# A change to a kernel

A Trainium2 kernel in raw Bass. Each change is traced through the code before it is run; then its result is given, and at the end why.

## The inputs

From the reference program:

~~~python
kernel_name = 'mk_prb_d1_jaxref_r8_c2dca7'
_drawn_inputs = setup_inputs
def setup_inputs(seed: int=0):
    np.random.seed(seed)
    _w = jnp.asarray
    def _L0_attn_setup():
        import math
        import jax, jax.numpy as jnp
        import numpy as np
        B, S, D, H = (1, 256, 256, 16)
        HD = D // H
        SCALE = HD ** (-0.5)
        EPS = 1e-05
        def _layernorm(y, w, b):
            mu = jnp.mean(y, -1, keepdims=True)
            var = jnp.mean((y - mu) ** 2, -1, keepdims=True)
            return (y - mu) * jax.lax.rsqrt(var + EPS) * w + b
        key = jax.random.key(seed)
        ks = jax.random.split(key, 8)
        std = D ** (-0.5)
        return {'x': jax.random.normal(ks[0], (B, S, D), jnp.float32), 'wq': jax.random.normal(ks[1], (D, D), jnp.float32) * std, 'wk': jax.random.normal(ks[2], (D, D), jnp.float32) * std, 'wv': jax.random.normal(ks[3], (D, D), jnp.float32) * std, 'wg': jax.random.normal(ks[4], (D, D), jnp.float32) * std, 'wo': jax.random.normal(ks[5], (D, D), jnp.float32) * std, 'ln_w': jnp.ones((D,), jnp.float32), 'ln_b': jnp.zeros((D,), jnp.float32)}
    _L0_attn_in = _L0_attn_setup()
    def _L0_ffn_setup():
        import jax, jax.numpy as jnp
        import numpy as np
        B, S, H = (1, 64, 256)
        I = 192
        E = 32
        K = 4
        SCALE = 1.8
        key = jax.random.key(seed)
        ks = jax.random.split(key, 9)
        init = lambda k, shape: jax.random.normal(k, shape, jnp.float32) * (1.0 / np.sqrt(shape[-1]))
        return {'x': jax.random.normal(ks[0], (B, S, H), jnp.float32), 'router_w': init(ks[1], (E, H)), 'router_b': jnp.zeros((E,), jnp.float32), 'gate_w': init(ks[2], (E, I, H)), 'up_w': init(ks[3], (E, I, H)), 'down_w': init(ks[4], (E, H, I)), 'shared_gate_w': init(ks[5], (I, H)), 'shared_up_w': init(ks[6], (I, H)), 'shared_down_w': init(ks[7], (H, I))}
    _L0_ffn_in = _L0_ffn_setup()
    _d = {'L0_attn_x': _L0_attn_in['x'], 'L0_attn_wq': _L0_attn_in['wq'], 'L0_attn_wk': _L0_attn_in['wk'], 'L0_attn_wv': _L0_attn_in['wv'], 'L0_attn_wg': _L0_attn_in['wg'], 'L0_attn_wo': _L0_attn_in['wo'], 'L0_attn_ln_w': _L0_attn_in['ln_w'], 'L0_attn_ln_b': _L0_attn_in['ln_b'], 'L0_ffn_router_w': _L0_ffn_in['router_w'], 'L0_ffn_router_b': _L0_ffn_in['router_b'], 'L0_ffn_gate_w': _L0_ffn_in['gate_w'], 'L0_ffn_up_w': _L0_ffn_in['up_w'], 'L0_ffn_down_w': _L0_ffn_in['down_w'], 'L0_ffn_shared_gate_w': _L0_ffn_in['shared_gate_w'], 'L0_ffn_shared_up_w': _L0_ffn_in['shared_up_w'], 'L0_ffn_shared_down_w': _L0_ffn_in['shared_down_w']}
    _x0 = _d['L0_attn_x']
    _d['L0_attn_x'] = jax.random.normal(jax.random.fold_in(jax.random.key(seed), 1), (2, 512, 256), dtype=_x0.dtype)
    del _x0
    return _d
def setup_inputs(seed=0):
    import zlib
    import numpy as np
    out = dict(_drawn_inputs(seed))
    spreads = {'L0_attn_ln_w': (1.0, 0.2), 'L0_attn_ln_b': (0.0, 0.1), 'L0_ffn_router_b': (0.0, 0.1)}
    factors = {}
    for name, (base, spread) in spreads.items():
        noise = np.random.default_rng([zlib.crc32(name.encode()), seed]).standard_normal(out[name].shape)
        drawn = base * np.exp(spread * noise) if base else spread * noise
        out[name] = jnp.asarray(drawn.astype(out[name].dtype))
    for name, factor in factors.items():
        out[name] = (out[name] * factor).astype(out[name].dtype)
    return out
~~~

## The kernel

This version passes the check below. Parts that the changes do not touch are left out, as marked.

~~~python
from contextlib import ExitStack
import numpy as np
import concourse.bass as bass
from concourse import mybir
F32 = mybir.dt.float32
BF16 = mybir.dt.bfloat16
U32 = mybir.dt.uint32
I32 = mybir.dt.int32
ALU = mybir.AluOpType
ACT = mybir.ActivationFunctionType
AX_X = mybir.AxisListType.X
P = 128
BATCH, SEQ, D = 2, 512, 256
TOK = BATCH * SEQ
NT = TOK // P
CPB = SEQ // P
KT = D // P
H, HD = 16, 16
HG = P // HD
SCALE = HD ** -0.5
EPS = 1e-5
E, TOPK, I = 32, 4, 192
# ... lines 23 to 26 left out
NA = NT * TOPK
# ... lines 28 to 30 left out
PAIRS = E // 2
# ... lines 32 to 34 left out
SUB = 32
# ... lines 36 to 40 left out
MAX_O = (TOPK * (TOK - P) // SUB) // SUBS
NB = E + MAX_O
# ... lines 43 to 46 left out
T_RANK, T_INVERT, T_EXPERT = 1, 4, 5
# ... lines 48 to 50 left out
CT = 32
# ... lines 52 to 117 left out
def build(nc, x, consts, decay, w_router, w_qkvg, w_out, lnwb, rbias, w_exp, w_ovf2, w_shared, xn_rows, xnt_rows, y_rows, out):
    with ExitStack() as ctx:
        def sb(name, shape, dt=F32):
            return ctx.enter_context(nc.sbuf_tensor(name, shape, dt))
        def sem(name):
            return ctx.enter_context(nc.semaphore(name))
# ... lines 124 to 128 left out
        def early(*shape, dt=F32):
            n = int(np.prod(shape)) * mybir.dt.size(dt) // 4
            ap = arena[:, used[0]:used[0] + n]
            used[0] += n
            assert used[0] <= arena.shape[1]
            if dt != F32:
                ap = ap.bitcast(dt)
            if len(shape) == 2:
                ap = ap.rearrange("p (a b) -> p a b", a=shape[0])
            return ap
# ... lines 139 to 144 left out
        eid_row = sb("eid_row", [1, P + 1], I32)
# ... lines 146 to 156 left out
        mask = early(NT, E, dt=BF16)
        lt_bf = early(P, dt=BF16)
        ones_bf = early(P, dt=BF16)
        ranks = early(NT, E)
        spill = early(NT, E)
        over_i = early(E, dt=I32)
# ... lines 163 to 173 left out
        inv = early(2 * NB)
# ... lines 175 to 178 left out
        eid = early(1)
# ... lines 180 to 183 left out
        st = early(H * P)
# ... lines 185 to 189 left out
        qd = early(2, KT * P)
# ... lines 191 to 194 left out
        var = early(NT)
        newton = early(NT)
        half_v = early(NT)
        gate = early(3, D)
        ktok = early(D)
        state = early(KT * P)
# ... lines 201 to 207 stand in the diff
        yT = early(KT * P)
        zT = early(KT * P)
        xg_mem = sb("xg_mem", [P, RING * D])
        xg = xg_mem[:, :].rearrange("p (a b) -> p a b", a=RING)
        pos_hot = xg_mem[:, :].bitcast(BF16).rearrange("p (a b) -> p a b", a=NA)
# ... lines 213 to 220 left out
        blk_code = h_mem[:, 0:NA * NB].bitcast(BF16).rearrange("p (a b) -> p a b", a=NA)
# ... lines 222 to 234 left out
        gidx = sb("gidx", [P, 1], U32)
        sidx = sb("sidx", [P, 1], U32)
# ... lines 237 to 244 stand in the diff
        c_in = sem("c_in")
        r_in = sem("r_in")
# ... lines 247 to 256 left out
        lg_sb = sem("lg_sb")
        qk_ps = sem("qk_ps")
        qk_sb = sem("qk_sb")
        q_ready = sem("q_ready")
# ... lines 261 to 266 stand in the diff
        xnt_in = sem("xnt_in")
        ws_in = sem("ws_in")
# ... lines 269 to 274 left out
        sc_sb = sem("sc_sb")
        kt_ps = sem("kt_ps")
        kt_sb = sem("kt_sb")
        pr_ps = sem("pr_ps")
        st_sb = sem("st_sb")
        y_ps = sem("y_ps")
        yn_sb = sem("yn_sb")
        z_sb = sem("z_sb")
        trb_ps = sem("trb_ps")
        trb_sb = sem("trb_sb")
        o_ps = sem("o_ps")
        res_sb = sem("res_sb")
# ... lines 287 to 296 left out
        rank_sb = sem("rank_sb")
        hot_sb = sem("hot_sb")
        inv_ps = sem("inv_ps")
        inv_sb = sem("inv_sb")
        eid_ps = sem("eid_ps")
        eid_in = sem("eid_in")
        eid_sb = sem("eid_sb")
# ... lines 304 to 343 left out
        def states_before(t):
            return sum(1 for u in range(t) if u % CPB < CPB - 1)
        def need(eng, semaphore, value):
            if not isinstance(value, int) or value > 0:
                eng.wait_ge(semaphore, value)
# ... lines 349 to 361 left out
        def _(sp):
# ... lines 363 to 371 left out
            for half in range(2):
                s = slice(half * NT // 2, (half + 1) * NT // 2)
                sp.wait_ge(xn_done, (half + 1) * NT // 2)
                sp.dma_start(xn_rows.rearrange("(t p) d -> p t d", p=P)[:, s, :], xn[:, s, :]).then_inc(xn_out, 16)
            sp.wait_ge(xnT_sb, NT // 2)
            sp.dma_start(xnt_rows, xnT[:, :, :].rearrange("p g n -> p (g n)")).then_inc(xnt_out, 16)
            def pairs_in(p, n):
                sp.dma_start(w_mem[:, p * PW:(p + n) * PW], w_exp[:, p * PW:(p + n) * PW]).then_inc(we_in[p + n - 1], 16)
            def overflow_in(first, signal):
                for j in range(SUBS):
                    e = sp.value_load(eid_row[0:1, bass.ds(first + j, 1)], min_val=0, max_val=E - 1)
                    sp.dma_start(o_mem[I2:P, j * OW + XW:(j + 1) * OW], w_ovf2[bass.ds(e * I2, I2), :]).then_inc(signal, 16)
            for p in range(0, EARLY, BATCH_IN):
                pairs_in(p, BATCH_IN)
            sp.wait_ge(xn_out, 32)
# ... lines 387 to 392 stand in the diff
                    sp.wait_ge(res_sb, NT)
                sp.wait_ge(we_in[p - 2 if p > EARLY else p - 1], 16)
                pairs_in(p, 1)
            sp.wait_ge(we_in[PAIRS - 1], 16)
            sp.dma_start(ws_mem[:, :], w_shared).then_inc(ws_in, 16)
# ... lines 398 to 400 left out
            sp.wait_ge(xt_ps, len(X_ORDER))
            sp.dma_start(xg_mem[:, :], xnt_rows).then_inc(xnt_in, 16)
            def later(q):
                sp.wait_ge(l_idx, q + 1)
# ... lines 405 to 410 left out
            for t in range(NT):
                sp.dma_start(back[:, t], y_v[t]).then_inc(back_in[t], 16)
            for t in TOTAL_ORDER:
                sp.wait_ge(tot_sb[t], sum(n == t for pair in DVE_PARTS for n, _, _ in pair) + (t in POOL_TILES))
                sp.dma_start(out_v[:, t, :], x_sb[:, t, :]).then_inc(out_done, 16)
            sp.wait_ge(out_done, 16 * NT)
        @block.scalar
        def _(act):
# ... lines 419 to 422 left out
            act.dma_start(rb[:, :], rbias.partition_broadcast(P)).then_inc(r_in, 16)
            def take_features(u):
# ... lines 425 to 442 stand in the diff
                nc.scalar.copy(xbT[:, p % 2, :], ps_xt[p % 2][:, :]).then_inc(xt_sb, 1)
            def take_overflow_tokens(j):
                act.wait_ge(xt_ps, X_AT["O", j] + 1)
                nc.scalar.copy(xbO, ps_ot[:, 0:KT * P]).then_inc(xt_sb, 1)
            def gate_unit(n):
                act.wait_ge(gu_ps, n + 1)
                gu, c = ps_gu[n % 2], slice(2 * P, 3 * P)
                nc.scalar.activation(silA[:, n % 2, :], gu[:, 0:P], ACT.Silu).then_inc(sil_sb, 1)
                nc.scalar.activation(silC[0:I2, n % 2, :], gu[I2:P, c], ACT.Silu).then_inc(sil_sb, 1)
            def gate_overflow(signal):
                nc.scalar.activation(silO[:, 0:P], ps_og[:, 0:P], ACT.Silu).then_inc(signal, 1)
                nc.scalar.activation(silO[:, P:I], ps_og[:, 2 * P + I2:MB], ACT.Silu).then_inc(signal, 1)
# ... lines 455 to 462 left out
            def copies(s, half):
                for b, base in enumerate(O_BASE):
# ... lines 465 to 467 left out
                    for j in range(SUBS):
                        if when[j] == (s, half):
                            if b == 0 and j == 0:
                                act.wait_ge(eid_sb, 1)
                                for p in range(PAIRS):
# ... lines 473 to 511 stand in the diff
                    take_transposed(NT - 1)
            def later(q):
                act.wait_ge(l_xt, q + 1)
                nc.scalar.copy(xbO, ps_ot[:, 0:KT * P]).then_inc(l_xb, 1)
# ... lines 516 to 529 left out
            for n in POOL_TILES:
                act.wait_ge(back_in[n], 16)
                for k in range(TOPK):
                    a = n * TOPK + k
                    nc.scalar.activation(back[:, n, k, :], back[:, n, k, :], ACT.Copy,
                                         scale=rw[:, a:a + 1]).then_inc(wtd_sb, 1)
        @block.gpsimd
        def _(pool):
            steps = [0]
            def step(ins):
                steps[0] += 1
                ins.then_inc(pool_seq, 1)
                pool.wait_ge(pool_seq, steps[0])
# ... lines 543 to 579 left out
            def spread_values(t):
                pool.wait_ge(vg_sb, 2 * (t + 1))
                if t >= 2:
                    pool.wait_ge(y_ps, t - 1)
                for par in range(2):
                    nc.gpsimd.tensor_copy(
                        vz[:, t % 2, :].rearrange("p (h c) -> p h c", c=2 * CT)[:, :, par * 3 * HD:par * 3 * HD + HD],
                        v[:, t % 2, :].rearrange("p (h d) -> p h d", d=2 * HD)[:, :, par * HD:(par + 1) * HD]
                    ).then_inc(vz_sb, 1)
            nc.gpsimd.memset(ones_bf[:, :], 1.0).then_inc(ones_sb, 1)
            pool.wait_ge(c_in, 16)
            nc.gpsimd.memset(ones_e[:, :], 1.0)
# ... lines 592 to 601 stand in the diff
                    for k in range(3 * (t - T_EXPERT), min(3 * (t - T_EXPERT) + 3, RING)):
                        gather(k)
# ... lines 604 to 623 left out
            for i, n in enumerate(POOL_TILES):
                pool.wait_ge(sadd_sb, n + 1)
                for k in range(TOPK):
                    pool.wait_ge(wtd_sb, TOPK * i + k + 1)
                    ins = nc.gpsimd.tensor_tensor(x_sb[:, n, :], x_sb[:, n, :], back[:, n, k, :], ALU.add)
# ... lines 629 to 633 left out
        def _(dve):
            steps = [0]
            def step(ins):
                steps[0] += 1
                ins.then_inc(dve_step, 1)
                dve.wait_ge(dve_step, steps[0])
            def inverse_sqrt(y, variance, v, a, h, between=()):
# ... lines 641 to 686 left out
            def take_logits():
                dve.wait_ge(lg_ps, NT)
                dve.wait_ge(r_in, 32)
                ins = nc.vector.tensor_tensor(logits[:, :, :], ps_po[:, 0:NT * E].rearrange("p (t e) -> p t e", t=NT),
                                              rb[:, :].unsqueeze(1).broadcast_to([P, NT, E]), ALU.add)
                ins.then_inc(lg_sb, 1)
            def choose_experts():
# ... lines 694 to 700 left out
                nc.vector.tensor_tensor(ex[:, :, :], top[:, :, 0:TOPK], top[:, :, 0:1].broadcast_to([P, NT, TOPK]),
                                        ALU.subtract).then_inc(soft_in, 1)
# ... lines 703 to 706 left out
                with nc.allow_low_precision(reason="the sums are 0 or 1"):
                    nc.vector.tensor_reduce(mask[:, :, :], chosen[:, :, :].rearrange("p (t k) e -> p t e k", k=TOPK),
                                            AX_X, ALU.add).then_inc(mask_sb, 1)
            def weigh_choices():
                dve.wait_ge(soft_ex, 1)
                step(nc.vector.reduce_sum(exs[:, :], ex[:, :, :], AX_X))
                step(nc.vector.reciprocal(exs[:, :], exs[:, :]))
                nc.vector.scalar_tensor_tensor(rw[:, :].rearrange("p (t k) -> p t k", k=TOPK), ex[:, :, :], RSCALE,
# ... lines 715 to 725 stand in the diff
                step(nc.vector.tensor_scalar(over_i[:, :], over_i[:, :], SUB.bit_length() - 1, None,
                                             ALU.logical_shift_right))
                step(nc.vector.tensor_copy(nsub[:, :], over_i[:, :]))
# ... lines 729 to 747 left out
            def one_hot_positions():
                nc.vector.tensor_tensor(pos_hot[:, :, :], cst[:, C_IO:C_IO + P].unsqueeze(1).broadcast_to([P, NA, P]),
                                        pos_f[:, :].unsqueeze(2).broadcast_to([P, NA, P]), ALU.is_equal)
            def one_hot_blocks():
                step(nc.vector.tensor_tensor(blk_hot[:, :, :], cst[:, C_IO:C_IO + NB].unsqueeze(1).broadcast_to([P, NA, NB]),
                                             blk_f[:, :].unsqueeze(2).broadcast_to([P, NA, NB]), ALU.is_equal))
                nc.vector.tensor_tensor(blk_code[:, :, 0:NB], blk_hot[:, :, :],
                                        cst[:, C_TK:C_TK + NA].unsqueeze(2).broadcast_to([P, NA, NB]), ALU.mult)
                nc.vector.tensor_scalar(blk_code[:, :, NB:2 * NB], blk_hot[:, :, :], cst[:, C_PI:C_PI + 1], None,
# ... lines 757 to 763 stand in the diff
                                        ALU.is_equal, ALU.mult)
                step(nc.vector.tensor_scalar(code_f[:, :], inv[:, 0:NB], float(P), float(-P), ALU.mult, ALU.add))
                step(nc.vector.tensor_tensor(code_f[:, :], code_f[:, :], unused[:, :], ALU.add))
# ... lines 767 to 773 left out
                step(nc.vector.tensor_scalar(le[:, :], ends[:, :], cst[:, C_PI:C_PI + 1], None, ALU.is_le))
                step(nc.vector.reduce_sum(eid[:, :], le[:, :], AX_X))
# ... lines 776 to 794 stand in the diff
                dve.wait_ge(pr_ps, states_before(t) + 1)
                first = t % CPB == 0
                to = state if first else pmask
                ins = nc.vector.tensor_tensor(to[:, :].rearrange("p (g n) -> p g n", g=KT),
                                              ps_po[:, 0:KT * P].rearrange("p (g n) -> p g n", g=KT),
                                              cst[:, C_BM:C_BM + P].unsqueeze(1).broadcast_to([P, KT, P]), ALU.mult)
                if first:
                    ins.then_inc(st_sb, 1)
                    return
                step(ins)
                for g in range(KT):
                    s = slice(g * P, (g + 1) * P)
                    last = nc.vector.scalar_tensor_tensor(state[:, s], state[:, s], cst[:, C_GC + g:C_GC + g + 1],
                                                          pmask[:, s], ALU.mult, ALU.add)
                last.then_inc(st_sb, 1)
# ... lines 810 to 824 stand in the diff
                need(dve, dn_ps, 2 * (p - 1))
                nc.vector.tensor_tensor(hA[:, n % 4, :], silA[:, n % 2, :], gu[:, P:2 * P], ALU.mult).then_inc(h_sb, 1)
                half = slice(0, I2) if n % 2 == 0 else slice(I2, P)
                nc.vector.tensor_tensor(hC[half, p % 2, :], silC[0:I2, n % 2, :], gu[0:I2, c], ALU.mult).then_inc(h_sb, 1)
# ... lines 829 to 832 left out
            def multiply_overflow(signal):
                nc.vector.tensor_tensor(hO[:, 0:P], silO[:, 0:P], ps_og[:, P:2 * P], ALU.mult).then_inc(signal, 1)
                nc.vector.tensor_tensor(hO[:, P:I], silO[:, P:I], ps_og[:, 2 * P:2 * P + I2], ALU.mult).then_inc(signal, 1)
            def results(s):
                for j in range(2):
                    dve.wait_ge(dn_ps, 2 * s + j + 1)
                    take_result(Y_AT["P", 2 * s + j], ps_dn[j])
            def overflow_result(j):
# ... lines 841 to 847 stand in the diff
                if s - 2 in O_BASE and s < PAIRS:
                    overflow_result(O_BASE.index(s - 2))
                if s < PAIRS:
# ... lines 851 to 858 left out
                    multiply_overflow(oh_sb)
# ... lines 860 to 902 stand in the diff
                nc.vector.tensor_copy(gidx[:, 0:1], codes[:, bass.ds(E + STATIC_O + q, 1), 0])
# ... lines 904 to 907 left out
                nc.vector.tensor_copy(ysb[:, 0, :], ps_og[:, 0:D]).then_inc(l_y, 1)
# ... lines 909 to 912 left out
            def shared_hidden(i):
# ... lines 914 to 916 left out
                for j in range(2):
                    half, c = slice(j * I2, (j + 1) * I2), slice(j * P, (j + 1) * P)
# ... lines 919 to 929 left out
            for pair in DVE_PARTS:
# ... lines 931 to 933 left out
                for k in range(TOPK):
                    for n, lo, hi in pair:
# ... lines 936 to 941 left out
                        ins = nc.vector.scalar_tensor_tensor(x_sb[:, n, lo:hi], back[:, n, k, lo:hi], rw[:, a:a + 1],
# ... lines 943 to 950 left out
        def _(pe):
# ... lines 952 to 967 left out
            def router_logits(t):
# ... lines 969 to 972 left out
                for g in range(KT):
                    last = nc.tensor.matmul(ps_po[:, t * E:(t + 1) * E], xnT[:, g, t * P:(t + 1) * P], wr[:, g, :],
                                            start=(g == 0), stop=(g == KT - 1))
                last.then_inc(lg_ps, 1)
# ... lines 977 to 997 stand in the diff
                return xnT[:, g, t * P:(t + 1) * P]
# ... lines 999 to 1004 stand in the diff
                        last = nc.tensor.matmul(ps_qk[:, m * P:(m + 1) * P], wqkvg[:, g, m * P:(m + 1) * P],
                                                tokens(g, t), start=(g == 0), stop=(g == KT - 1))
                last.then_inc(qk_ps, 1)
            def project_vg(t):
                if t >= 1:
                    pe.wait_ge(vg_sb, 2 * t)
                for g in range(KT):
# ... lines 1012 to 1073 stand in the diff
                for g in range(KT):
                    for par in range(2):
                        for r in range(HG // 2):
                            s = 4 * r + 2 * g + par
                            h = head_of_slot(s)
                            last = nc.tensor.matmul(ps_y[CT * r:CT * (r + 1), g * P:(g + 1) * P],
                                                    vz[:, t % 2, h * CT:(h + 1) * CT], st[:, s * P:(s + 1) * P],
                                                    start=(g == 0 and par == 0 and t % CPB == 0),
                                                    stop=(par == 1), skip_group_check=True)
                last.then_inc(y_ps, 1)
            def transpose_outputs(t):
                pe.wait_ge(yt_sb, t + 1)
                for g in range(KT):
                    last = nc.tensor.transpose(ps_y[:, D + g * P:D + (g + 1) * P], yT[:, g * P:(g + 1) * P], ident)
# ... lines 1088 to 1103 stand in the diff
                last.then_inc(o_ps, 1)
            def transpose_pair(p):
                for j in range(2):
                    k = AT["P", 2 * p + j]
                    pe.wait_ge(tok_in[k % RING], 16 * (k // RING + 1))
                if p >= 2:
                    pe.wait_ge(xt_sb, X_AT["P", 2 * (p - 2)] + 1)
                for j in range(2):
                    k = AT["P", 2 * p + j]
                    for g in range(KT):
                        last = nc.tensor.transpose(ps_xt[p % 2][:, (2 * g + j) * P:(2 * g + j + 1) * P],
                                                   xg[:, k % RING, g * P:(g + 1) * P], ident)
                last.then_inc(xt_ps, 1)
# ... lines 1117 to 1120 left out
            def gate_up(n):
                p, j = n // 2, n % 2
                pe.wait_ge(xt_sb, X_AT["P", 2 * p] + 1)
                need(pe, h_sb, 2 * (n - 1))
                if j == 0:
                    pe.wait_ge(we_in[landed_with(p)], 16)
                w = pair_weights(p)
                for m in range(3):
                    for g in range(KT):
                        o = j * EW + g * MB + m * P
                        last = nc.tensor.matmul(ps_gu[j][:, m * P:(m + 1) * P], w[:, o:o + P],
                                                xbT[:, p % 2, (2 * g + j) * P:(2 * g + j + 1) * P],
                                                start=(g == 0), stop=(g == KT - 1))
                last.then_inc(gu_ps, 1)
            def down(p):
# ... lines 1136 to 1143 left out
                for j in range(2):
                    rows = slice(j * I2, (j + 1) * I2)
                    nc.tensor.matmul(ps_dn[j][:, 0:D], hC[rows, p % 2, :], w2[rows],
                                     start=False, stop=True).then_inc(dn_ps, 1)
            def overflow_gate_up():
                for g in range(KT):
                    for j in range(SUBS):
                        rows = slice(SUB * j, SUB * (j + 1))
                        o = j * OW + g * MB
                        last = nc.tensor.matmul(ps_og[rows, 0:MB], xbO[:, g * P + SUB * j:g * P + SUB * (j + 1)],
                                                o_mem[:, o:o + MB], start=(g == 0), stop=(g == KT - 1),
                                                skip_group_check=True)
# ... lines 1156 to 1160 left out
            def overflow_down():
                for j in range(SUBS):
                    rows = slice(SUB * j, SUB * (j + 1))
                    nc.tensor.matmul(ps_og[rows, 0:D], hTO[:, SUB * j:SUB * (j + 1)],
                                     o_mem[:, j * OW + KT * MB:j * OW + XW], start=True, stop=False, skip_group_check=True)
                for j in range(SUBS):
                    rows = slice(SUB * j, SUB * (j + 1))
                    last = nc.tensor.matmul(ps_og[rows, 0:D], hTO[I2:P, P + SUB * j:P + SUB * (j + 1)],
                                            o_mem[I2:P, j * OW + XW:(j + 1) * OW], start=False, stop=True,
                                            skip_group_check=True)
# ... lines 1171 to 1177 stand in the diff
                pe.wait_ge(wo_in[j], 16 * SUBS)
                overflow_gate_up().then_inc(og_ps, 1)
            def transpose_hidden(j):
                pe.wait_ge(oh_sb, 2 * (j + 1))
                transpose_overflow_hidden().then_inc(oht_ps, 1)
            def down_overflow(j):
# ... lines 1184 to 1195 stand in the diff
                    down_overflow(O_BASE.index(s - 2))
                if s in O_BASE:
                    k = AT["O", O_BASE.index(s)]
                    pe.wait_ge(tok_in[k % RING], 16 * (k // RING + 1))
                    pe.wait_ge(res_sb, NT)
# ... lines 1201 to 1211 stand in the diff
                if s == 1:
                    transpose_back(NT - 1)
# ... lines 1214 to 1226 left out
                for t in range(m * NT // 4, (m + 1) * NT // 4):
                    router_logits(t)
# ... lines 1229 to 1262 stand in the diff
            def later(q):
                pe.wait_ge(l_tok, 16 * (q + 1))
# ... lines 1265 to 1288 left out
            def shared_down(i):
# ... lines 1290 to 1296 left out
                for j in range(2):
                    rows = slice(j * I2, (j + 1) * I2)
# ... lines 1299 to 1359 left out
~~~

## The check

Each version is built for the chip and then run in the instruction-level simulator with its race detector on. The run must end, and the outputs must be finite and agree with the reference within bounds. A version can fail by a data race, a semaphore race, a deadlock, NaN or inf, wrong values, a read of memory that it has not written, or a refusal by the build. The simulator fills memory that was never written with NaN and refuses most reads of bytes that still belong to an earlier tile.

## Change 1, to the kernel above

~~~diff
--- before.py
+++ after.py
@@ -201,7 +201,9 @@
         pmask = early(KT * P)
         ystats = early(6)
         ymv = early(2)
-        yrstd = early(1)
+        yrstd = early(2)
+        shift_y = early(2)
+        ytok = early(2, D)
         yn = early(2, D)
         z1 = early(D)
         z = early(2, D)
@@ -237,8 +239,8 @@
         back = w_early[:, 0:NA * D].rearrange("p (t k d) -> p t k d", t=NT, k=TOPK)
         bank = [ctx.enter_context(nc.psum_tensor(f"bank{i}", [P, 512], F32)) for i in range(8)]
         ps_tr, ps_qk, ps_vg, ps_sg, ps_s0, ps_s1, ps_y, ps_po = bank
-        ps_s = [ps_s0, ps_s1]
-        ps_xt, ps_gu, ps_dn, ps_og, ps_ot = [ps_qk, ps_vg], [ps_sg, ps_s0], [ps_s1, ps_y], ps_tr, ps_po
+        ps_s = [ps_s0, ps_s1, ps_sg, ps_tr]
+        ps_xt, ps_gu, ps_dn, ps_og, ps_ot = [ps_qk, ps_vg], [ps_s0, ps_s1], [ps_sg, ps_tr], ps_y, ps_po
         ps_sa, ps_sc = ps_xt, ps_gu
         ident = cst[:, C_ID:C_ID + P]
         x_in = [sem(f"x_in{i}") for i in range(NT // 2)]
@@ -261,6 +263,8 @@
         vz_sb = sem("vz_sb")
         yt_sb = sem("yt_sb")
         yt_ps = sem("yt_ps")
+        ytok_sb = sem("ytok_sb")
+        nm_sb = sem("nm_sb")
         vg_ps = sem("vg_ps")
         vg_sb = sem("vg_sb")
         xnt_out = sem("xnt_out")
@@ -387,6 +391,7 @@
             sp.wait_ge(eid_sb, 1)
             sp.wait_ge(qk_ps, NT)
             sp.wait_ge(vg_ps, NT)
+            sp.wait_ge(kt_ps, states_before(NT))
             sp.wait_ge(xnt_out, 16)
             for p in range(EARLY, PAIRS):
                 if p == EARLY + 3:
@@ -425,18 +430,30 @@
                 act.wait_ge(xnT_ps, u + 1)
                 nc.scalar.copy(xnT[:, :, 2 * u * P:2 * (u + 1) * P],
                                ps_s[u % 2][:, :].rearrange("p (g n) -> p g n", g=KT)).then_inc(xnT_sb, 1)
-            def take_projections(t):
+            def take_queries_keys(t):
                 act.wait_ge(qk_ps, t + 1)
                 nc.scalar.copy(qk[:, t % 2, :], ps_qk[:, :]).then_inc(qk_sb, 1)
+            def take_values_gate(t):
                 act.wait_ge(vg_ps, t + 1)
                 nc.scalar.copy(v[:, t % 2, :], ps_vg[:, 0:D]).then_inc(vg_sb, 1)
+                if t >= 3:
+                    act.wait_ge(z_sb, t - 2)
                 nc.scalar.activation(gate[:, t % 3, :], ps_vg[:, D:2 * D], ACT.Silu).then_inc(vg_sb, 1)
             def take_transposed(t):
                 act.wait_ge(trb_ps, t + 1)
-                nc.scalar.copy(zT[:, :], ps_tr[:, 2 * P:4 * P]).then_inc(trb_sb, 1)
+                nc.scalar.copy(zT[:, :], ps_po[:, D:2 * D]).then_inc(trb_sb, 1)
             def take_outputs(t):
                 act.wait_ge(y_ps, t + 1)
                 nc.scalar.copy(yT[:, :], ps_y[:, 0:D]).then_inc(yt_sb, 1)
+            def take_output_tokens(t):
+                act.wait_ge(yt_ps, t + 1)
+                nc.scalar.copy(ytok[:, t % 2, :], ps_y[:, D:2 * D]).then_inc(ytok_sb, 1)
+            def normalise_output(t):
+                act.wait_ge(nm_sb, t + 1)
+                if t >= 2:
+                    act.wait_ge(z_sb, t - 1)
+                nc.scalar.activation(yn[:, t % 2, :], ytok[:, t % 2, :], ACT.Identity, scale=yrstd[:, t % 2:t % 2 + 1],
+                                     bias=shift_y[:, t % 2:t % 2 + 1]).then_inc(yn_sb, 1)
             def take_pair_tokens(p):
                 act.wait_ge(xt_ps, X_AT["P", 2 * p] + 1)
                 need(act, gu_ps, 2 * (p - 1))
@@ -473,39 +490,51 @@
                                     act.wait_ge(we_in[landed_with(p)], 16)
                             copy_static(b, j)
             def expert_step(s):
-                if s + 1 < PAIRS:
+                if 0 < s < PAIRS - 1:
                     take_pair_tokens(s + 1)
                 if s - 2 in O_BASE:
                     act.wait_ge(oht_ps, O_BASE.index(s - 2) + 1)
                     take_overflow_hidden().then_inc(oht_sb, 1)
-                if 0 < s < PAIRS:
+                if s < PAIRS:
                     gate_unit(2 * s)
+                if s == 0:
+                    take_output_tokens(NT - 1)
+                    take_transposed(NT - 2)
                 if s in O_BASE:
                     take_overflow_tokens(O_BASE.index(s))
                 copies(s, 0)
                 if s < PAIRS:
                     gate_unit(2 * s + 1)
+                if s == 0:
+                    normalise_output(NT - 1)
                 copies(s, 1)
                 if s - 1 in O_BASE:
                     act.wait_ge(og_ps, O_BASE.index(s - 1) + 1)
                     gate_overflow(osil_sb)
             take_features(0)
-            take_projections(0)
+            take_queries_keys(0)
+            take_values_gate(0)
             for u in range(1, NT // 2):
                 take_features(u)
             for t in range(NT):
+                if t >= 1:
+                    take_output_tokens(t - 1)
                 if t + 1 < NT:
-                    take_projections(t + 1)
-                if t == NT - 1:
+                    take_queries_keys(t + 1)
+                else:
                     take_pair_tokens(0)
+                if t >= 2:
+                    take_transposed(t - 2)
                 if t >= 1:
-                    take_transposed(t - 1)
-                if t == NT - 1:
-                    gate_unit(0)
+                    normalise_output(t - 1)
+                if t + 1 < NT:
+                    take_values_gate(t + 1)
+                else:
+                    take_pair_tokens(1)
+                take_outputs(t)
                 if t == 0:
                     act.wait_ge(soft_in, 1)
                     nc.scalar.activation(ex[:, :, :], ex[:, :, :], ACT.Exp).then_inc(soft_ex, 1)
-                take_outputs(t)
             for s in range(PAIRS + 1):
                 expert_step(s)
                 if s == 1:
@@ -592,10 +621,11 @@
             nc.gpsimd.tensor_copy(lt_bf[:, :], cst[:, C_LT:C_LT + P]).then_inc(pool_cst, 1)
             step(nc.gpsimd.memset(vz[:, :, :], 0.0))
             mask_queries(0)
+            spread_values(0)
             for t in range(NT):
-                spread_values(t)
                 if t + 1 < NT:
                     mask_queries(t + 1)
+                    spread_values(t + 1)
                 if t >= 1:
                     gate_output(t - 1)
                 if t >= T_EXPERT:
@@ -715,11 +745,11 @@
                                                exs[:, :].unsqueeze(2).broadcast_to([P, NT, TOPK]), ALU.mult, ALU.mult)
             def take_ranks():
                 dve.wait_ge(rank_ps, 1)
-                r = ps_y[:, D:2 * D].rearrange("p (t e) -> p t e", t=NT)
+                r = ps_qk[:, D:2 * D].rearrange("p (t e) -> p t e", t=NT)
                 nc.vector.tensor_tensor(ranks[:, :, :], r, cst[:, C_EB:C_EB + E].unsqueeze(1).broadcast_to([P, NT, E]),
                                         ALU.add)
                 nc.vector.tensor_scalar(spill[:, :, :], r, float(P), None, ALU.is_ge)
-                nc.vector.tensor_scalar(over_i[:, :], ps_y[:, 0:E], float(P), float(SUB - 1 - P), ALU.max, ALU.add
+                nc.vector.tensor_scalar(over_i[:, :], ps_qk[:, 0:E], float(P), float(SUB - 1 - P), ALU.max, ALU.add
                                         ).then_inc(rank_sb, 1)
             def assign_slots():
                 dve.wait_ge(rank_sb, 1)
@@ -757,7 +787,7 @@
                                         ALU.mult).then_inc(hot_sb, 1)
             def take_inverse():
                 dve.wait_ge(inv_ps, 1)
-                nc.vector.tensor_copy(inv[:, :], ps_y[:, D:D + 2 * NB]).then_inc(inv_sb, 1)
+                nc.vector.tensor_copy(inv[:, :], ps_qk[:, 0:2 * NB]).then_inc(inv_sb, 1)
             def make_codes():
                 dve.wait_ge(inv_sb, 1)
                 nc.vector.tensor_scalar(unused[:, :], inv[:, 0:NB], 0.0, cst[:, C_FILL:C_FILL + 1],
@@ -776,19 +806,19 @@
                 nc.vector.tensor_scalar(eid[:, :], eid[:, :], float(E - 1), None, ALU.min).then_inc(eid_in, 1)
             def take_block_experts():
                 dve.wait_ge(eid_ps, 1)
-                nc.vector.tensor_copy(eid_row[:, 0:P], ps_y[0:1, D:D + P]).then_inc(eid_sb, 1)
+                nc.vector.tensor_copy(eid_row[:, 0:P], ps_qk[0:1, 0:P]).then_inc(eid_sb, 1)
             def decay_scores(t, r):
                 dve.wait_ge(sc_ps, 4 * t + r + 1)
                 if t == 0 and r == 0:
                     dve.wait_ge(d_in, 16)
                     dve.wait_ge(xn_out, 32)
                     dve.wait_ge(xnT_ps, NT // 2)
-                nc.vector.tensor_tensor(st[:, 4 * r * P:4 * (r + 1) * P], ps_s[r % 2][:, :],
+                nc.vector.tensor_tensor(st[:, 4 * r * P:4 * (r + 1) * P], ps_s[r][:, :],
                                         dec[:, 4 * r * P:4 * (r + 1) * P], ALU.mult).then_inc(sc_sb, 1)
             def decay_keys(t):
                 dve.wait_ge(kt_ps, states_before(t) + 1)
                 nc.vector.tensor_tensor(ktok[:, :].rearrange("p (h d) -> p h d", h=H),
-                                        ps_tr[:, 0:D].rearrange("p (h d) -> p h d", h=H),
+                                        ps_po[:, 0:D].rearrange("p (h d) -> p h d", h=H),
                                         cst[:, C_KD:C_KD + H].unsqueeze(2).broadcast_to([P, H, HD]),
                                         ALU.mult).then_inc(kt_sb, 1)
             def update_state(t):
@@ -810,15 +840,14 @@
             def add_residual(t):
                 dve.wait_ge(o_ps, t + 1)
                 nc.vector.tensor_tensor(x_sb[:, t, :], x_sb[:, t, :], ps_po[:, D:2 * D], ALU.add).then_inc(res_sb, 1)
-            def normalise_output(t, between=()):
-                dve.wait_ge(yt_ps, t + 1)
-                step(nc.vector.bn_stats(ystats[:, :], ps_y[:, D:2 * D]))
+            def output_moments(t):
+                s = slice(t % 2, t % 2 + 1)
+                dve.wait_ge(ytok_sb, t + 1)
+                step(nc.vector.bn_stats(ystats[:, :], ytok[:, t % 2, :]))
                 step(nc.vector.bn_aggr(ymv[:, :], ystats[:, :]))
-                inverse_sqrt(yrstd[:, :], ymv[:, 1:2], var[:, 0:1], newton[:, 0:1], half_v[:, 0:1], between)
-                if t >= 2:
-                    dve.wait_ge(z_sb, t - 1)
-                nc.vector.tensor_scalar(yn[:, t % 2, :], ps_y[:, D:2 * D], ymv[:, 0:1], yrstd[:, :],
-                                        ALU.subtract, ALU.mult).then_inc(yn_sb, 1)
+                inverse_sqrt(yrstd[:, s], ymv[:, 1:2], var[:, 0:1], newton[:, 0:1], half_v[:, 0:1])
+                nc.vector.scalar_tensor_tensor(shift_y[:, s], ymv[:, 0:1], -1.0, yrstd[:, s], ALU.mult, ALU.mult
+                                               ).then_inc(nm_sb, 1)
             def multiply_unit(n):
                 dve.wait_ge(sil_sb, 2 * (n + 1))
                 gu, p, c = ps_gu[n % 2], n // 2, slice(2 * P, 3 * P)
@@ -841,7 +870,7 @@
                 dve.wait_ge(od_ps, j + 1)
                 take_result(Y_AT["O", j], ps_og)
             def expert_step(s, middle=None):
-                if 0 < s < PAIRS:
+                if s < PAIRS:
                     multiply_unit(2 * s)
                 if middle:
                     middle()
@@ -860,43 +889,41 @@
                 if s - 2 in O_BASE and s == PAIRS:
                     overflow_result(O_BASE.index(s - 2))
             for t in range(NT):
-                decay_scores(t, 0)
-                decay_scores(t, 1)
+                for r in range(HG // 2):
+                    decay_scores(t, r)
+                if t == 0:
+                    take_logits()
+                if t % CPB > 0:
+                    update_state(t - 1)
+                if t >= 1:
+                    output_moments(t - 1)
+                if t == T_RANK:
+                    take_ranks()
+                    assign_slots()
+                if t == T_RANK + 1:
+                    weigh_choices()
+                    one_hot_positions()
+                if t == T_RANK + 2:
+                    one_hot_blocks()
+                if t == T_INVERT:
+                    take_inverse()
+                    make_codes()
+                if t == T_EXPERT:
+                    take_block_experts()
+                if t >= 2:
+                    add_residual(t - 2)
                 if t % CPB < CPB - 1:
                     decay_keys(t)
                 if t == 0:
-                    take_logits()
-                if t >= 1:
-                    normalise_output(t - 1)
-                decay_scores(t, 2)
-                decay_scores(t, 3)
-                if t == T_RANK:
-                    take_ranks()
-                if t == T_INVERT:
-                    take_inverse()
-                if t == T_EXPERT:
-                    take_block_experts()
-                if t == 0:
                     choose_experts()
-                if t % CPB < CPB - 1:
-                    update_state(t)
-                if t == T_RANK:
-                    assign_slots()
-                if t == T_RANK + 1:
-                    one_hot_positions()
-                if t == T_RANK + 2:
-                    one_hot_blocks()
-                if t + 1 == NT:
-                    multiply_unit(0)
-                if t == T_RANK:
-                    weigh_choices()
-                if t == T_INVERT:
-                    make_codes()
-                if t >= 1:
-                    add_residual(t - 1)
-            normalise_output(NT - 1)
+            def finish_attention(s):
+                if s == 0:
+                    output_moments(NT - 1)
+                    add_residual(NT - 2)
+                if s == 2:
+                    add_residual(NT - 1)
             for s in range(PAIRS + 1):
-                expert_step(s, (lambda: add_residual(NT - 1)) if s == 2 else None)
+                expert_step(s, lambda: finish_attention(s))
             def later(q):
                 for w in range(YRING):
                     dve.wait_ge(sent[w], 16 * SENT[w])
@@ -977,21 +1004,21 @@
             def route_ranks():
                 pe.wait_ge(pool_cst, 1)
                 pe.wait_ge(mask_sb, 1)
-                nc.tensor.matmul(ps_y[:, D:2 * D], lt_bf[:, :], mask[:, :, :].rearrange("p t e -> p (t e)"),
+                nc.tensor.matmul(ps_qk[:, D:2 * D], lt_bf[:, :], mask[:, :, :].rearrange("p t e -> p (t e)"),
                                  start=True, stop=False, skip_group_check=True)
                 for t in range(NT - 1):
                     after = NT - 1 - t
-                    nc.tensor.matmul(ps_y[:, D + (t + 1) * E:2 * D].rearrange("p (t e) -> p t e", e=E), ones_bf[:, :],
+                    nc.tensor.matmul(ps_qk[:, D + (t + 1) * E:2 * D].rearrange("p (t e) -> p t e", e=E), ones_bf[:, :],
                                      mask[:, t:t + 1, :].broadcast_to([P, after, E]),
                                      start=False, stop=True, skip_group_check=True)
                 for t in range(NT):
-                    last = nc.tensor.matmul(ps_y[:, 0:E], ones_bf[:, :], mask[:, t, :],
+                    last = nc.tensor.matmul(ps_qk[:, 0:E], ones_bf[:, :], mask[:, t, :],
                                             start=False, stop=(t == NT - 1), skip_group_check=True)
                 last.then_inc(rank_ps, 1)
             def route_inverse():
                 pe.wait_ge(hot_sb, 1)
                 for a in range(NA):
-                    last = nc.tensor.matmul(ps_y[:, D:D + 2 * NB], pos_hot[:, a, :], blk_code[:, a, :],
+                    last = nc.tensor.matmul(ps_qk[:, 0:2 * NB], pos_hot[:, a, :], blk_code[:, a, :],
                                             start=(a == 0), stop=(a == NA - 1))
                 last.then_inc(inv_ps, 1)
             def tokens(g, t):
@@ -999,6 +1026,12 @@
             def project_qk(t, between=lambda m: None):
                 if t >= 1:
                     pe.wait_ge(qk_sb, t)
+                if t == T_RANK + 2:
+                    pe.wait_ge(rank_sb, 1)
+                if t == T_INVERT + 2:
+                    pe.wait_ge(inv_sb, 1)
+                if t == T_EXPERT + 2:
+                    pe.wait_ge(eid_sb, 1)
                 for m in range(2 * KT):
                     between(m)
                     for g in range(KT):
@@ -1012,62 +1045,53 @@
                     last = nc.tensor.matmul(ps_vg[:, :], tokens(g, t), wqkvg[:, g, 2 * D:4 * D],
                                             start=(g == 0), stop=(g == KT - 1))
                 last.then_inc(vg_ps, 1)
-            def scores(t, half):
-                if half == 0:
-                    pe.wait_ge(q_ready, 3 * (t + 1))
-                if t + half > 0:
-                    pe.wait_ge(sc_sb, 4 * t + 2 * half)
+            def scores(t):
+                pe.wait_ge(q_ready, 3 * (t + 1))
+                if t >= 1:
+                    pe.wait_ge(sc_sb, 4 * t)
                 for g in range(KT):
-                    for b in range(2):
-                        rows = slice(CT * (2 * half + b), CT * (2 * half + b + 1))
+                    for r in range(HG // 2):
+                        rows = slice(CT * r, CT * (r + 1))
                         q = qeo[rows, t % 2, :].rearrange("p (a n) -> p a n", a=2)[:, :, g * P:(g + 1) * P]
-                        last = nc.tensor.matmul(ps_s[b][:, 2 * g * P:2 * (g + 1) * P],
+                        last = nc.tensor.matmul(ps_s[r][:, 2 * g * P:2 * (g + 1) * P],
                                                 qk[rows, t % 2, (KT + g) * P:(KT + g + 1) * P],
                                                 q, start=True, stop=True)
                         if g == KT - 1:
                             last.then_inc(sc_ps, 1)
             def transpose_keys(t):
+                if t == 0:
+                    pe.wait_ge(lg_sb, 1)
+                if t >= 2:
+                    pe.wait_ge(res_sb, t - 1)
+                need(pe, st_sb, states_before(t))
                 for g in range(KT):
-                    last = nc.tensor.transpose(ps_tr[:, g * P:(g + 1) * P],
+                    last = nc.tensor.transpose(ps_po[:, g * P:(g + 1) * P],
                                                qk[:, t % 2, (KT + g) * P:(KT + g + 1) * P], ident)
                 last.then_inc(kt_ps, 1)
             def route(t):
-                if t >= 1:
-                    pe.wait_ge(yn_sb, t)
+                pe.wait_ge(qk_sb, t + 2)
                 if t == T_RANK:
                     route_ranks()
                 if t == T_INVERT:
                     route_inverse()
                 if t == T_EXPERT:
                     pe.wait_ge(eid_in, 1)
-                    nc.tensor.matmul(ps_y[0:1, D:D + P], eid[:, :], ident[:, :], start=True, stop=True).then_inc(eid_ps, 1)
+                    nc.tensor.matmul(ps_qk[0:1, 0:P], eid[:, :], ident[:, :], start=True, stop=True).then_inc(eid_ps, 1)
+            def chunk_products(t):
+                pe.wait_ge(kt_sb, states_before(t) + 1)
+                pe.wait_ge(vg_sb, 2 * (t + 1))
+                for g in range(KT):
+                    last = nc.tensor.matmul(ps_po[:, g * P:(g + 1) * P], ktok[:, g * P:(g + 1) * P],
+                                            v[:, t % 2, g * P:(g + 1) * P], start=True, stop=True)
+                last.then_inc(pr_ps, 1)
             def from_state(t):
-                if t == T_RANK:
-                    pe.wait_ge(rank_sb, 1)
-                if t == T_INVERT:
-                    pe.wait_ge(inv_sb, 1)
-                if t == T_EXPERT:
-                    pe.wait_ge(eid_sb, 1)
+                need(pe, ytok_sb, t)
                 if t % CPB == 0:
                     return
                 pe.wait_ge(st_sb, states_before(t))
                 for g in range(KT):
-                    last = nc.tensor.matmul(ps_y[:, g * P:(g + 1) * P], state[:, g * P:(g + 1) * P],
-                                            qd[:, t % 2, g * P:(g + 1) * P], start=(g == 0), stop=False, skip_group_check=True)
-                if t % CPB < CPB - 1:
-                    last.then_inc(pr_ps, 1)
-            def chunk_products(t):
-                pe.wait_ge(kt_sb, states_before(t) + 1)
-                pe.wait_ge(vg_sb, 2 * (t + 1))
-                if t == 0:
-                    pe.wait_ge(lg_sb, 1)
-                if t >= 2:
-                    pe.wait_ge(res_sb, t - 1)
-                for g in range(KT):
-                    last = nc.tensor.matmul(ps_po[:, g * P:(g + 1) * P], ktok[:, g * P:(g + 1) * P],
-                                            v[:, t % 2, g * P:(g + 1) * P], start=True, stop=True)
-                if t % CPB == 0:
-                    last.then_inc(pr_ps, 1)
+                    nc.tensor.matmul(ps_y[:, g * P:(g + 1) * P], state[:, g * P:(g + 1) * P],
+                                     qd[:, t % 2, g * P:(g + 1) * P], start=(g == 0), stop=False, skip_group_check=True)
             def weigh_values(t):
                 pe.wait_ge(sc_sb, 4 * t + 4)
                 pe.wait_ge(vz_sb, 2 * (t + 1))
@@ -1088,16 +1112,15 @@
                 last.then_inc(yt_ps, 1)
             def transpose_back(t):
                 pe.wait_ge(z_sb, t + 1)
+                pe.wait_ge(st_sb, states_before(t + 2))
+                need(pe, res_sb, t)
                 for g in range(KT):
-                    last = nc.tensor.transpose(ps_tr[:, (2 + g) * P:(3 + g) * P], z[:, t % 2, g * P:(g + 1) * P], ident)
+                    last = nc.tensor.transpose(ps_po[:, D + g * P:D + (g + 1) * P], z[:, t % 2, g * P:(g + 1) * P], ident)
                 last.then_inc(trb_ps, 1)
             def project_out(t):
                 pe.wait_ge(trb_sb, t + 1)
                 if t == 0:
                     pe.wait_ge(w_in, 48)
-                pe.wait_ge(st_sb, states_before(min(t + 2, NT)))
-                if t >= 1:
-                    pe.wait_ge(res_sb, t)
                 o = ps_po[:, D:2 * D]
                 for g in range(KT):
                     last = nc.tensor.matmul(o, zT[:, g * P:(g + 1) * P], wo[:, g, :], start=(g == 0), stop=(g == KT - 1))
@@ -1171,7 +1194,7 @@
                 return last
             def gate_up_overflow(j):
                 pe.wait_ge(xt_sb, X_AT["O", j] + 1)
-                pe.wait_ge(trb_sb, NT)
+                pe.wait_ge(ytok_sb, NT)
                 if j >= 1:
                     pe.wait_ge(ys_sb, Y_AT["O", j - 1] + 1)
                 pe.wait_ge(ow_sb, SUBS * (j + 1))
@@ -1184,12 +1207,15 @@
                 pe.wait_ge(oht_sb, j + 1)
                 overflow_down().then_inc(od_ps, 1)
             def expert_step(s):
-                if s + 1 < PAIRS:
+                if 0 < s < PAIRS - 1:
                     transpose_pair(s + 1)
                 if s - 2 in O_BASE and s < PAIRS:
                     transpose_hidden(O_BASE.index(s - 2))
-                if 0 < s < PAIRS:
+                if s < PAIRS:
                     gate_up(2 * s)
+                if s == 0:
+                    transpose_outputs(NT - 1)
+                    transpose_back(NT - 2)
                 if s == 2:
                     project_out(NT - 1)
                 if s - 2 in O_BASE and s < PAIRS:
@@ -1201,11 +1227,11 @@
                     transpose_overflow(xg[:, k % RING, :]).then_inc(xt_ps, 1)
                 if s < PAIRS:
                     gate_up(2 * s + 1)
+                if s == 0:
+                    project_out(NT - 2)
                 if s - 1 in O_BASE[:-1]:
                     gate_up_overflow(O_BASE.index(s - 1))
                 if s >= 1:
-                    if s == 1:
-                        pe.wait_ge(yn_sb, NT)
                     down(s - 1)
                 if s - 1 == O_BASE[-1]:
                     gate_up_overflow(STATIC_O - 1)
@@ -1229,34 +1255,28 @@
             project_qk(1, some_logits)
             for t in range(NT):
                 more = t + 1 < NT
-                scores(t, 0)
+                scores(t)
+                if t % CPB > 0:
+                    chunk_products(t - 1)
                 if t >= 1:
                     transpose_outputs(t - 1)
+                if 1 <= t < NT - 1:
+                    project_qk(t + 1)
+                if not more:
+                    transpose_pair(0)
+                if t >= 2:
+                    transpose_back(t - 2)
+                if more:
+                    project_vg(t + 1)
+                    route(t)
+                else:
+                    transpose_pair(1)
+                if t >= 2:
+                    project_out(t - 2)
+                from_state(t)
+                weigh_values(t)
                 if t % CPB < CPB - 1:
                     transpose_keys(t)
-                if t == 0:
-                    project_vg(1)
-                elif more:
-                    project_qk(t + 1)
-                else:
-                    transpose_pair(0)
-                scores(t, 1)
-                route(t)
-                if t % CPB < CPB - 1:
-                    chunk_products(t)
-                from_state(t)
-                if t >= 1 and more:
-                    project_vg(t + 1)
-                if t >= 1:
-                    if t % CPB < CPB - 1:
-                        pe.wait_ge(kt_sb, states_before(t) + 1)
-                    transpose_back(t - 1)
-                if not more:
-                    gate_up(0)
-                weigh_values(t)
-                if t >= 1:
-                    project_out(t - 1)
-            transpose_outputs(NT - 1)
             pe.wait_ge(vg_sb, 2 * NT)
             for s in range(PAIRS + 1):
                 expert_step(s)
~~~

### Trace

**Step 1. The hunks in order.**
- Arena: `yrstd` grows from 1 to 2 columns, and `shift_y` (2) and `ytok` (2×256) are new.
- Banks: `ps_s` becomes s0, s1, sg, tr. `ps_gu` becomes s0, s1, `ps_dn` becomes sg, tr, and `ps_og` becomes `ps_y`.
- Semaphores: `ytok_sb` and `nm_sb` are new.
- SP: `kt_ps` is awaited before the late weight loads.
- ACT: projections are split in two, the z transpose is read from `ps_po`, `take_output_tokens` and `normalise_output` are new, and the loop and `expert_step` are reordered.
- Pool: `spread_values` runs one tile ahead.
- DVE: ranks, inverse and expert ids are read from `ps_qk`, scores from four banks, keys from `ps_po`. `output_moments` is new, the loop is reordered, and `finish_attention` is added.
- PE: routing writes `ps_qk`, scores run in one pass, `transpose_keys` and `transpose_back` write `ps_po`, `pr_ps` is raised by `chunk_products` only, `project_out` loses its `st_sb` and `res_sb` waits, and the loop is reordered.

**Step 2. Arena.** The growth is 1 + 2 + 512 = 515 words, 2060 bytes. The size of `arena` is in left-out lines, so the `assert` cannot be evaluated. The weight region guarded by the new `kt_ps` wait is also left out. `kt_ps` rises for t = 0, 1, 2, 4, 5, 6, so 6 times, and `states_before(8)` is 6, so that wait is met.

**Step 3. Routing in `ps_qk`.** Can routing overwrite projections that ACT has not read? `route(t)` waits `qk_sb, t + 2`, and `project_qk(t + 1)` precedes it, so ACT has read tile t+1. Is a routing result overwritten before DVE reads it? `route(1)` is followed by `project_qk(3)`, which waits `rank_sb`; `route(4)` by `project_qk(6)`, which waits `inv_sb`; `route(5)` by `project_qk(7)`, which waits `eid_sb`. The first rank matmul has `start=True`, which by the Trainium skill's PSUM page clears the written bits of the whole bank over its quadrants, so the later `0:E` sums begin by overwriting. This use of the bank is ordered.

**Step 4. `ps_po`, first trips.** At t=0, `transpose_keys(0)` waits `lg_sb`, which DVE raises in `take_logits`, placed before `decay_keys(0)`. At t=1, `chunk_products(0)` waits `kt_sb` ≥ 1, and DVE's `update_state(0)` waits `pr_ps` ≥ 1. At t=2, `transpose_back(0)` waits `z_sb` ≥ 1 and `st_sb` ≥ `states_before(2)` = 2; `update_state(1)` at DVE trip 2 supplies the second. `project_out(0)` waits `trb_sb` ≥ 1. `transpose_keys(2)` waits `res_sb` ≥ 1 and `st_sb` ≥ 2. PE writes are thus held off from the DVE and ACT reads of this bank.

**Step 5. Middle trip, t=4.** No `chunk_products(3)` and no `update_state(3)` run. `transpose_back(2)` waits `st_sb` ≥ `states_before(4)` = 3, reached at trip 3, and `res_sb` ≥ 2, raised by `add_residual(1)` at DVE trip 3. `transpose_keys(4)` waits `res_sb` ≥ 3 from `add_residual(2)`, which DVE places before `decay_keys(4)`. No cycle appears.

**Step 6. Double buffers.** `qk` slot (t+1)%2 is rewritten after `qk_ps` ≥ t+2, issued on PE after `scores(t)` and after `transpose_keys(t-1)`; the tensor page says matmuls complete in program order. `v` is rewritten after `vg_ps` ≥ t+2, behind `chunk_products(t-1)`. `gate` has three slots, and the new `z_sb, t - 2` wait covers the reader three tiles back. `ytok` slot t%2 is rewritten after ACT has run `normalise_output(t-2)`, which waited `nm_sb`, so the DVE read is over too. `yrstd` and `shift_y` are rewritten after `ytok_sb, t + 1`, behind the same ACT instruction. Scale and bias as [P,1] operands are legal for an ACTIVATE by the ScalarE page.

**Step 7. `transpose_pair(1)` into `ps_vg` at t=7.** It has no `vg_sb` wait of its own, and `chunk_products(6)` waits only for 14. However, `transpose_outputs(6)` waits `yt_sb` ≥ 7, raised by `take_outputs(6)`, which ACT issues after `take_values_gate(7)`. ACT is strict FIFO, so the bank has been read. `transpose_pair(0)` in `ps_qk` is covered likewise. The order of pairs on `xt_ps` remains 0, 1, 2, so `X_AT` still fits.

**Step 8. Last trip and expert step 0.** `gate_up(0)` into s0 follows `weigh_values(7)`, which waited `sc_sb` ≥ 32. `transpose_outputs(7)` waits `yt_sb` ≥ 8. `transpose_back(6)` waits `z_sb` ≥ 7, `st_sb` ≥ `states_before(8)` and `res_sb` ≥ 6. The st target counts u = 0, 1, 2, 4, 5, 6, which is 6. `project_out(6)` waits `trb_sb` ≥ 7, given by ACT's `take_transposed(NT - 2)`. DVE's `output_moments(7)` and then `add_residual(6)` follow. The step runs through.

**Step 9. Expert step 1.** PE's unchanged lines read `if s == 1:` and `transpose_back(NT - 1)`, so t=7. Its new line is `pe.wait_ge(st_sb, states_before(t + 2))`, that is `states_before(9)`. The helper is `sum(1 for u in range(t) if u % CPB < CPB - 1)` with CPB = 4. Over u = 0..8 the counted values are 0, 1, 2, 4, 5, 6 and 8, because 8 % 4 = 0. The target is 7.

How often does `st_sb` rise? `update_state` raises it once per call, either at `ins.then_inc(st_sb, 1)` or at `last.then_inc(st_sb, 1)`. The DVE loop calls it under `if t % CPB > 0: update_state(t - 1)`, for t = 1, 2, 3, 5, 6, 7. That is 6 increments, and `finish_attention` calls none. The removed `project_out` wait used `states_before(min(t + 2, NT))`, which capped the count at 6; the moved wait lost that cap.

So PE waits for 7 while the semaphore stops at 6. `trb_ps` then never reaches 8, ACT stays in `take_transposed(NT - 1)`, `res_sb` never reaches 8, and SP stays at `sp.wait_ge(res_sb, NT)`. No printed line can raise `st_sb` again.

**Step 10. Weighing.** The unreachable wait is certain on every schedule. The bank moves, the routing reads and the new buffers closed, and the arena total cannot be formed from the printed lines. The forecast is a hang on PE at the end of expert step 1, with `st_sb` at 6 against a wait for 7.

Verdict before the run: it deadlocks (chance of passing: 3 in 100).

### Result

The version deadlocked.

~~~text
DeadlockException: Deadlock detected!
simulate(): machine quiescent with 6 timeline(s) still parked — deadlock:
  The program has branches, so an instruction said to be still to come may never run.
  Core 0: PE is stuck at I-3342 (EventSemaphore, just before kernel.py:1118): st_sb (Sem140) is 6 and must be >= 7. Everything found on this core that adds to it has run; DVE I-2238 (TensorScalarPtr, kernel.py:837) is the last in program order.
  Core 0: PL is stuck at I-1446 (EventSemaphore, just before kernel.py:598): xt_ps (Sem193) is 3 and must be >= 4. PE I-3351 (Matmult, kernel.py:1137) would add 1, but comes 7 instructions after I-3342, where PE is stuck; 16 more instructions would add to it.
  Core 0: ACT is stuck at I-653 (TensorCopy, kernel.py:444): trb_ps (Sem144) is 7 and must be >= 8. PE I-3344 (Matmult, kernel.py:1118) would add 1, but comes 2 instructions after I-3342, where PE is stuck.
  Core 0: DVE is stuck at I-2310 (EventSemaphore, just before kernel.py:855): sil_sb (Sem196) is 8 and must be >= 10. ACT I-658 (Activation, kernel.py:467) would add 1, but comes 3 instructions after I-653, where ACT is stuck; 55 more instructions would add to it.
  Core 0: SP is stuck at I-84 (EventSemaphore, just before kernel.py:383): res_sb (Sem147) is 7 and must be >= 8. DVE I-2314 (TensorTensor, kernel.py:842) would add 1, but comes 3 instructions after I-2310, where DVE is stuck.
~~~

## Trying a fix

Step 9 found this fault: PE parks in `transpose_back(NT - 1)`, wanting `st_sb` 7 while six `update_state` calls give 6. A repair must restore the cap at `NT`; removing the wait would unguard `ps_po`. No other printed `states_before` argument exceeds `NT`.

~~~diff
--- before.py
+++ after.py
@@ -1113,5 +1113,5 @@
             def transpose_back(t):
                 pe.wait_ge(z_sb, t + 1)
-                pe.wait_ge(st_sb, states_before(t + 2))
+                pe.wait_ge(st_sb, states_before(min(t + 2, NT)))
                 need(pe, res_sb, t)
                 for g in range(KT):
~~~

For t = 7 the target becomes 6, which `st_sb` has reached; t below 7 is unchanged. `transpose_back(7)` then raises `trb_ps` to 8, freeing ACT, DVE, SP and Pool in turn. No buffer or count is added. The risk is a race or wrong value in later expert steps, where the new owners of `ps_gu`, `ps_dn` and `ps_og` have not yet run and some lines are left out. That weighs moderately. Chance of passing: 82 in 100.

The patched version passed the check.

The run confirms the restored cap: the patched version passed, though it was not run on a chip. The patch cures the fault and gives up nothing of the change; the cap is not the only repair, because the helper `states_before` could hold it instead, or the wait could be left out for t = 7 alone, since `transpose_back(6)` has already waited for 6. The forecast calls the owners of `ps_gu` not yet run; in fact "sil_sb (Sem196) is 8" shows that gate units 0 to 3 had already used `ps_gu`, and `down(0)`, which writes `ps_dn`, stands before `transpose_back(NT - 1)` on PE, so it had run too.

## Why change 1 failed

A wait needs increments that reach its value; the rule comes from the code and the message. Before the change, `min(t + 2, NT)` in `project_out` kept the target within the real state updates, and `transpose_back` had no `st_sb` wait. A chip would hang too: the Trainium skill's page on debugging hangs names unsatisfiable semaphore waits as a cause.

The trace in hindsight. Step 9 decided it, and its chain through `trb_ps`, ACT and `res_sb` to SP matches the message. Step 8's target for `transpose_back(6)` is reachable, so the run passes expert step 0 as traced.

Step 2 left the arena size open because it stands in left-out lines; the program was built and simulated, so the 2060 bytes fitted. The bank moves and double buffers closed in steps 3 to 8 are borne out in the simulator by the patched version, which differs from the failing one only in the cap.

To carry over. When a semaphore wait with a computed target moves into another function, evaluate the target at the last call and compare it with the total number of increments, and check that any clamp such as `min(t + 2, NT)` moved with it.
